# A change to a kernel

A Trainium2 kernel in raw Bass for eight cores. Each change is traced through the code before it is run; then its result is given, and at the end why.

## The inputs

From the reference program:

~~~python
kernel_name = 'mk_adaln_d1_jaxref_1024_6d6243'
~~~

The reference program's inputs, by name, type and shape, before any split over the cores:

~~~text
L0_attn_x: float32 [8, 4096, 1024]
L0_attn_k1: float32 [16, 1024]
L0_attn_k2: float32 [16, 1024]
L0_attn_k3: float32 [16, 1024]
L0_attn_a1: float32 [16, 64, 1]
L0_attn_a2: float32 [16, 64, 1]
L0_attn_b1: float32 [16, 64, 1]
L0_attn_b2: float32 [16, 64, 1]
L0_attn_c: float32 [16, 64, 1]
L0_attn_value_weight: float32 [16, 1024, 64]
L0_attn_output_weight: float32 [16, 1024, 64]
L0_ffn_routing_token: float32 [1024]
L0_ffn_light_gamma: float32 [1024]
L0_ffn_light_w1: float32 [1024, 512]
L0_ffn_light_b1: float32 [512]
L0_ffn_light_w2: float32 [512, 1024]
L0_ffn_light_b2: float32 [1024]
L0_ffn_heavy_gamma: float32 [1024]
L0_ffn_heavy_w1: float32 [1024, 4096]
L0_ffn_heavy_b1: float32 [4096]
L0_ffn_heavy_w2: float32 [4096, 1024]
L0_ffn_heavy_b2: float32 [1024]
L0_c: float32 [8, 1024]
L0_wmod: float32 [1024, 6144]
~~~

## The kernel

This version passes the check below. Parts that the changes do not touch are left out, as marked.

~~~python
import numpy as np
from contextlib import ExitStack
import concourse.bass as bass
import concourse.mybir as mybir
from concourse.bass_utils import run_bass_kernel_spmd
F32 = mybir.dt.float32
BF16 = mybir.dt.bfloat16
I32 = mybir.dt.int32
AF = mybir.ActivationFunctionType
ALU = mybir.AluOpType
AX = mybir.AxisListType
IOA = bass.IndirectOffsetOnAxis
B, N, D = 8, 4096, 1024
H = 16
NCH = 32
STR = 1028
NSUP = 1024
NG = NSUP // 128
NITER = 49
NBIS = 46
DH, DL = 4096, 512
BIGF = float(1 << 20)
PIH = 1.5707963267948966
NEARLY = 17
FIX_CHUNKS, FIX_PER = 7, 7
BIS_CHUNKS, BIS_PER = 16, 3
NXS = 8
MASK_CHUNK = FIX_CHUNKS + BIS_CHUNKS
class Count:
    def __init__(self):
        self.n = 0
    def up(self):
        self.n += 1
        return 1
SEMS = (
    "consts_sp", "consts_pool", "cvec", "wm0", "wm1", "wv", "k123", "ow", "rtok",
    "mod_out", "mod_in", "iota", "gb_row", "lb2", "hb2", "lb1", "lg", "hg", "lw1", "lw2",
    "onesq", "onesqb", "hw1", "hw2_0", "hw2_1", "hw2_2", "hw2_3", "scat0", "scat1", "scat2", "goff", "hb1",
    "xg0", "xg1", "y_add", "spill", "y0", "y1",
    "silu", "modmm", "modev", "modrow_a", "modrow_b", "mabs", "modfT", "modf", "modfb", "bc_mm", "bc_ev",
    "sbr_red", "sbr_mm", "sbr_ev", "bias_mm", "bias_ev", "folded", "trig_b", "sinu", "g12", "cosv", "pmm", "pev",
    "arena", "kcol",
    "negm", "stat1", "hbf", "hbf_used", "hTe", "xproj", "vals", "proj_read", "cr", "dx", "pe2x", "p2c", "p2e",
    "cv", "vals_read", "cum", "tot", "carry", "t1", "den_read", "rden", "num", "outbf", "outbf_used", "oTe", "oproj",
    "xm", "negm2", "stat2", "h2b", "stat3", "sred", "st2", "z2w",
    "dve", "act",
    "gb_mm", "gb_ev", "lb2g", "hb2g", "lwf", "es_in", "es", "rt_v", "rt_t", "rt_own", "dve2",
    "l_hbf", "l_tp", "l_hT", "l_w1", "l_gel", "l_tp2", "l_oT", "l_w2", "l_xo", "hw1f", "hw2f", "slots",
    "h_hbf", "h_tp", "h_hT", "h_w1", "h_gel", "h_tp2", "h_oT", "h_w2", "h_ev",
)
def build():
    nc = bass.Bass("TRN2", target_bir_lowering=False)
    T = {}
    S = {}
    with ExitStack() as ctx:
        _declare(nc, ctx, T)
        for name in SEMS:
            S[name] = ctx.enter_context(nc.semaphore(name))
        for k in range(NXS):
            S["x", k] = ctx.enter_context(nc.semaphore(f"x{k}"))
        with nc.Block() as block:
            @block.sync
            def _(e):
                sp_program(e, T, S)
            @block.scalar
            def _(e):
                act_program(e, T, S)
            @block.vector
            def _(e):
                dve_program(e, T, S, nc)
            @block.tensor
            def _(e):
                pe_program(e, T, S)
            @block.gpsimd
            def _(e):
                pool_program(e, T, S)
    return nc
def _declare(nc, ctx, T):
    def d(name, shape, dtype=F32, kind="ExternalInput"):
        T[name] = nc.dram_tensor(name, list(shape), dtype, kind=kind).ap()
    def sb(name, shape, dtype=F32):
        T[name] = ctx.enter_context(nc.sbuf_tensor(name, list(shape), dtype))[:]
    def ps(name, shape, dtype=F32):
        T[name] = ctx.enter_context(nc.psum_tensor(name, list(shape), dtype))[:]
    d("x_in", [N, D]); d("cvecF", [128, 8]); d("wmod", [D, 6 * D])
    d("WV", [D, D]); d("OW", [D, D]); d("K123", [D, 48])
    d("trigF", [128, 40])
    d("rtok", [1, D]); d("lgF", [128, 8]); d("hgF", [128, 8])
    d("lw1", [D, DL]); d("lw2", [DL, D]); d("hw1", [D, DH]); d("hw2", [DH, D])
    d("lb1", [1, DL]); d("lb2", [1, D]); d("hb1", [1, DH]); d("hb2", [1, D])
    d("c_U", [128, 128]); d("c_id", [128, 128])
    d("c_ones1", [1, 128]); d("c_ones2", [128, 128])
    d("c_rs", [4, 3 * 128]); d("c_oh3", [128, 9])
    d("c_rrow", [128, 128]); d("c_ncrow", [128, NCH]); d("c_iotaw", [128, NCH * 8], I32)
    d("y", [N, D], kind="ExternalOutput")
    d("d_mod", [1, 6 * D], kind="Internal")
    d("d_x", [N, STR], kind="Internal")
    d("d_goff", [NSUP, 8], I32, kind="Internal")
    ps("pVA", [128, 512]); ps("pVB", [128, 512]); ps("pX", [128, 512])
    ps("pCA", [128, 512]); ps("pCB", [128, 512]); ps("pCR", [128, 512])
    ps("pT", [128, 1024], BF16); ps("pTOT", [128, 512])
    sb("x", [128, NCH * STR])
    sb("WVb", [128, 8 * 1024], BF16)
    sb("OWb", [128, 8 * 1024], BF16)
    sb("K123b", [128, 8 * 48], BF16)
    sb("Ub", [128, 128], BF16)
    sb("idb", [128, 128], BF16)
    sb("ones1b", [1, 128], BF16); sb("ones1f", [1, 128], F32)
    sb("rsb", [4, 3 * 128], BF16); sb("oh3b", [128, 9], BF16)
    sb("biasrow", [1, 1072], BF16)
    sb("CB1b", [128, 1024]); sb("SBb", [128, 1024]); sb("Rb", [128, 1024])
    sb("carry_acc", [4, 512])
    sb("cvt", [128, 1024], BF16)
    sb("sbr_col", [128, 1])
    sb("p1s", [128, 512]); sb("p2s", [128, 512])
    sb("s_sb", [128, NCH]); sb("es", [128, NCH])
    sb("hbf", [128, 1024], BF16); sb("hT", [128, 1024], BF16)
    sb("crbf", [128, 16], BF16)
    sb("carry", [4, 512], BF16)
    sb("big1", [128, 2048])
    sb("outbf", [128, 1024], BF16); sb("outT", [128, 1024], BF16)
    sb("cp1", [128, 16]); sb("cpc", [128, 16]); sb("dxc", [128, 32]); sb("dx", [128, 32])
    sb("p2c", [128, 16]); sb("p2e", [128, 16]); sb("pe2x", [128, 16])
    sb("den", [128, 16]); sb("rden", [128, 16]); sb("dent", [128, 16])
    sb("bst", [128, 8]); sb("bcnt", [128, 1], BF16)
    sb("h2", [128, 1024])
    sb("tA", [128, 1]); sb("tB", [128, 1]); sb("tC", [128, 1]); sb("tD", [128, 1])
    sb("tE", [128, 1]); sb("tG", [128, 1]); sb("tH", [128, 1])
    sb("r0", [1, 8]); sb("kcol", [128, 6])
    x = T["x"]
    base = NEARLY * STR
    def xv(off, nfloat):
        assert off + nfloat <= (NCH - NEARLY) * STR, (off, nfloat)
        return x[:, base + off: base + off + nfloat]
    T["v_g1"] = xv(0, 1024)
    T["v_g2"] = xv(1024, 1024)
    T["v_sv"] = xv(2048, 256)
    T["v_cvv"] = xv(2304, 256)
    T["v_su"] = xv(2560, 128)
    T["v_cu"] = xv(2688, 128)
    T["v_rr"] = xv(2816, 128)
    T["v_ncr"] = xv(2944, 32)
    T["v_wpc"] = (xv(3072, 1024).bitcast(BF16), xv(4096, 1024).bitcast(BF16))
    T["v_GAb"] = xv(5120, 1024)
    T["v_row1"] = xv(6144, 1024)[0:1, :]
    T["v_row2"] = xv(7168, 1024)[0:1, :]
    T["v_stg"] = xv(8192, 128)[0:48, :]
    T["modrow"] = xv(8704, 6144)[0:1, :]
    T["modF"] = xv(14848, 48)
    T["modFb"] = xv(14896, 24).bitcast(BF16)
    T["trigp"] = xv(14920, 40)
    T["tF3"] = T["p2s"][:, 96:128]
    T["slot_i32"] = T["p2s"][:, 384:416].bitcast(I32)
    T["eqb"] = T["p2s"][:, 416:432].bitcast(BF16)
    T["supb"] = T["p2s"][:, 432:448].bitcast(BF16)
    T["rowP"] = T["p2s"][:, 448:480][0:1, :]
    T["rowQ"] = T["p2s"][:, 480:512][0:1, :]
    T["hb2gb"] = T["carry_acc"][:, 0:512].bitcast(BF16)[0:1, :]
    T["tF"] = T["p1s"][:, 416:448]
    T["tF2"] = T["p1s"][:, 448:480]
    T["t1v"] = T["big1"][:, 0:1024]
    T["t2v"] = T["big1"][:, 1024:2048]
    T["z2"] = T["big1"][:, 1024:2048]
    T["z2a"] = T["big1"][:, 0:1024]
    T["hb1bA"] = T["Rb"][:, 0:1024].bitcast(BF16)[0:1, :]
    T["hb1bB"] = T["big1"][:, 0:1024].bitcast(BF16)[0:1, :]
    T["iotaw"] = T["p1s"][:, 0:256].bitcast(I32)
    T["msk"] = T["p1s"][:, 256:288]
    T["gehi"] = T["p1s"][:, 288:320]
    T["eqm"] = T["p1s"][:, 320:352]
    T["msup"] = T["p1s"][:, 384:416]
    T["goff"] = T["p2s"][:, 0:NG * 8].bitcast(I32)
    T["lb1b"] = T["p2s"][:, 128:384].bitcast(BF16)[0:1, :]
    T["cvA"] = T["cvt"][:, 0:512]
    T["cvB"] = T["cvt"][:, 512:1024]
    T["GBb2"] = T["Rb"]
    T["lb2gb"] = T["biasrow"][0:1, 0:1024]
    T["v_lw1b"] = T["WVb"][:, 0:4096]
    T["v_lw2b"] = T["WVb"][:, 4096:8192]
    T["v_hw1b"] = x[:, 0:16384].bitcast(BF16)
    T["v_hw2b"] = x[:, 16448:32832].bitcast(BF16)
# ... lines 182 to 190 left out
    T["h_tps"] = (T["pT"], T["pTOTb"])
def xrow(T, c):
    return T["x"][:, c * STR: c * STR + 1024]
def pad(T, c, k):
    return T["x"][:, c * STR + 1024 + k: c * STR + 1024 + k + 1]
def heads(ap, n):
    return ap.rearrange("p (h a) -> p h a", h=n)
def per_head(ap, n):
    return ap.unsqueeze(2).to_broadcast([128, n, 64])
def sp_program(e, T, S):
# ... lines 201 to 205 left out
    for c in range(NEARLY):
        if c >= NXS:
            e.wait_ge(S["x", c % NXS], 16 * (c // NXS))
        e.dma_start(xrow(T, c), T["x_in"][c * 128:(c + 1) * 128, :]).then_inc(S["x", c % NXS], 16)
    e.wait_ge(S["modrow_a"], 2)
    e.wait_ge(S["modrow_b"], 2)
# ... lines 212 to 216 left out
    for c in range(NEARLY, NCH):
        if c >= NXS:
            e.wait_ge(S["x", c % NXS], 16 * (c // NXS))
        e.dma_start(xrow(T, c), T["x_in"][c * 128:(c + 1) * 128, :]).then_inc(S["x", c % NXS], 16)
    for c in range(NCH):
        e.wait_ge(S["st2"], c + 1)
        e.dma_start(T["d_x"][c * 128:(c + 1) * 128, :],
                    T["x"][:, c * STR:(c + 1) * STR]).then_inc(S["spill"], 16)
    e.wait_ge(S["sred"], NCH)
    e.dma_start(T["Rb"][0:1, 0:1024], T["d_mod"][0:1, 5120:6144]).then_inc(S["gb_row"], 16)
    e.dma_start(T["h2"][0:1, 0:1024], T["lb2"]).then_inc(S["lb2"], 16)
    e.dma_start(T["dx"][:, 0:8], T["lgF"]).then_inc(S["lg"], 16)
    e.dma_start(T["dx"][:, 8:16], T["hgF"]).then_inc(S["hg"], 16)
    e.dma_start(T["iotaw"], T["c_iotaw"]).then_inc(S["iota"], 16)
    e.wait_ge(S["oproj"], NCH)
# ... lines 232 to 246 left out
def pool_program(e, T, S):
# ... lines 248 to 267 left out
    for c in range(NCH):
        e.wait_ge(S["t1"], c + 1)
        e.tensor_tensor(T["t1v"], T["t1v"], T["t2v"], ALU.add).then_inc(S["num"], 1)
        e.wait_ge(S["num"], c + 1)
        e.wait_ge(S["rden"], c + 1)
        if c > 0:
            e.wait_ge(S["outbf_used"], c)
        e.tensor_tensor(heads(T["outbf"], 16), heads(T["t1v"], 16), per_head(T["rden"], 16),
                        ALU.mult).then_inc(S["outbf"], 1)
    e.wait_ge(S["sred"], NCH)
    e.dma_start(T["lb1b"], T["lb1"]).then_inc(S["lb1"], 16)
    e.wait_ge(S["vals"], NCH)
    e.dma_start(T["v_lw1b"].rearrange("p (s o) -> p s o", s=8),
                T["lw1"].rearrange("(s p) o -> p s o", p=128)).then_inc(S["lw1"], 16)
# ... lines 282 to 308 left out
    def gather(g):
        if g >= 2:
            e.wait_ge(S["h_hbf"], g - 1)
        e.indirect_dma_start(T["xg"][g % 2], None, T["d_x"],
                             IOA(T["goff"][:, g * 8: g * 8 + 1], 0)).then_inc(S[f"xg{g % 2}"], 16)
    for g in range(NG):
        gather(g)
        if g > 0:
# ... lines 317 to 319 left out
            e.indirect_dma_start(T["y"], IOA(T["goff"][:, (g - 1) * 8: (g - 1) * 8 + 1], 0),
                                 T["h_f"][(g - 1) % 2], None, compute_op=ALU.add).then_inc(S["y_add"], 16)
    e.wait_ge(S["h_ev"], NG)
    e.wait_ge(S["y_add"], 16 * (NG - 1))
    e.indirect_dma_start(T["y"], IOA(T["goff"][:, (NG - 1) * 8: (NG - 1) * 8 + 1], 0),
                         T["h_f"][(NG - 1) % 2], None, compute_op=ALU.add).then_inc(S["y_add"], 16)
def act_program(e, T, S):
    act = Count()
    mr = T["modrow"]
    row1, row2 = T["v_row1"], T["v_row2"]
    e.wait_ge(S["cvec"], 16)
    e.activation(T["hbf"][:, 0:8], T["h2"][:, 0:8], AF.Silu).then_inc(S["silu"], 1)
    for q in range(3):
        e.wait_ge(S["modmm"], 8 * (q + 1))
        for g, bank in enumerate(("pVA", "pVB", "pX", "pCA")):
            e.copy(mr[:, q * 2048 + g * 512: q * 2048 + (g + 1) * 512],
                   T[bank][0:1, :]).then_inc(S["modev"], 1)
    e.wait_ge(S["modev"], 8)
    e.sign(row1, mr[:, 2048:3072]).then_inc(S["mabs"], 1)
    e.activation(row2, mr[:, 2048:3072], AF.Abs).then_inc(S["mabs"], 1)
    e.wait_ge(S["modev"], 12)
    e.wait_ge(S["modrow_a"], 2)
    e.sign(row1, mr[:, 5120:6144]).then_inc(S["mabs"], 1)
    e.activation(row2, mr[:, 5120:6144], AF.Abs).then_inc(S["mabs"], 1)
    e.wait_ge(S["mod_in"], 16)
    e.activation(T["hT"][0:48, 0:128], T["v_stg"], AF.Copy).then_inc(S["modfT"], 1)
    e.wait_ge(S["modfT"], 2)
    e.copy(T["modF"], T["pT"][:, 0:48]).then_inc(S["modf"], 1)
    e.wait_ge(S["modf"], 1)
    e.copy(T["modFb"], T["modF"]).then_inc(S["modfb"], 1)
    for k, dst in enumerate(("CB1b", "SBb", "Rb", "v_GAb")):
        for hcol in range(2):
            e.wait_ge(S["bc_mm"], 2 * k + hcol + 1)
            e.copy(T[dst][:, hcol * 512:(hcol + 1) * 512], T["pVB"]).then_inc(S["bc_ev"], 1)
    e.wait_ge(S["sbr_mm"], 1)
    e.copy(T["sbr_col"], T["pVB"][:, 0:1]).then_inc(S["sbr_ev"], 1)
    for grp, (lo, hi) in enumerate(((0, 512), (512, 1024), (1024, 1072))):
        e.wait_ge(S["bias_mm"], grp + 1)
        e.copy(T["biasrow"][:, lo:hi], T["pCB"][0:1, 0:hi - lo]).then_inc(S["bias_ev"], 1)
    tg = T["trigp"]
    e.wait_ge(S["consts_sp"], 64)
    e.wait_ge(S["trig_b"], 1)
    e.wait_ge(S["kcol"], 1)
    n = 0
    for ser in range(2):
        acol = tg[:, 16 * ser: 16 * ser + 8]
        bcol = tg[:, 16 * ser + 8: 16 * ser + 16]
        bpi = T["dx"] if ser == 0 else T["dxc"]
        pdst = T["p1s"] if ser == 0 else T["p2s"]
        for k in range(8):
            if n > 0:
                e.wait_ge(S["g12"], n)
            e.activation(T["v_su"], T["v_rr"], AF.Sin, scale=acol[:, k:k + 1]).then_inc(S["sinu"], 1)
            e.activation(T["v_cu"], T["v_rr"], AF.Sin, bias=T["kcol"][:, 0:1],
                         scale=acol[:, k:k + 1]).then_inc(S["sinu"], 1)
            e.activation(T["v_sv"][:, k * 32:(k + 1) * 32], T["v_ncr"], AF.Sin,
                         bias=bcol[:, k:k + 1], scale=acol[:, k:k + 1])
            e.activation(T["v_cvv"][:, k * 32:(k + 1) * 32], T["v_ncr"], AF.Sin,
                         bias=bpi[:, k:k + 1], scale=acol[:, k:k + 1]).then_inc(S["cosv"], 1)
            n += 1
            for hh in range(2):
                h = 2 * k + hh
                e.wait_ge(S["pmm"], 16 * ser + h + 1)
                e.copy(pdst[:, h * 32:(h + 1) * 32], T["pX"][:, 0:32]).then_inc(S["pev"], 1)
    def second_norm(c):
        e.wait_ge(S["negm2"], c + 1)
        if c > 0:
            e.wait_ge(S["sred"], c)
        e.activation(T["z2a"], xrow(T, c), AF.Square, bias=T["tE"][:, 0:1],
                     accum_out=T["tG"][:, 0:1]).then_inc(S["act"], act.up())
        e.wait_ge(S["act"], act.n)
        e.activation(T["tG"], T["tG"], AF.Ln, scale=T["kcol"][:, 1:2],
                     bias=T["kcol"][:, 2:3]).then_inc(S["act"], act.up())
        e.wait_ge(S["act"], act.n)
        e.activation(T["tG"], T["tG"], AF.Exp, scale=T["kcol"][:, 3:4]).then_inc(S["stat2"], 1)
        e.wait_ge(S["h2b"], c + 1)
        e.activation(T["z2a"], T["h2"], AF.Square, accum_out=T["tH"][:, 0:1]).then_inc(S["act"], act.up())
        e.wait_ge(S["act"], act.n)
        e.activation(T["tH"], T["tH"], AF.Ln, bias=T["kcol"][:, 4:5]).then_inc(S["act"], act.up())
        e.wait_ge(S["act"], act.n)
        e.activation(T["tH"], T["tH"], AF.Exp, scale=T["kcol"][:, 3:4],
                     bias=T["kcol"][:, 5:6]).then_inc(S["stat3"], 1)
    def copy_out(c):
        e.wait_ge(S["outbf_used"], c + 1)
        if c > 0:
            e.wait_ge(S["oproj"], c)
        e.copy(T["outT"], T["pT"]).then_inc(S["oTe"], 1)
    for c in range(NCH):
        e.wait_ge(S["negm"], c + 1)
        if c > 0:
            e.wait_ge(S["hbf_used"], c)
        e.activation(T["hbf"], xrow(T, c), AF.Square, bias=T["tB"][:, 0:1],
                     accum_out=T["tC"][:, 0:1]).then_inc(S["act"], act.up())
        e.wait_ge(S["act"], act.n)
        e.activation(T["tC"], T["tC"], AF.Ln, scale=T["kcol"][:, 1:2],
                     bias=T["kcol"][:, 2:3]).then_inc(S["act"], act.up())
        e.wait_ge(S["act"], act.n)
        e.activation(T["tC"], T["tC"], AF.Exp, scale=T["kcol"][:, 3:4]).then_inc(S["stat1"], 1)
        e.wait_ge(S["hbf_used"], c + 1)
        if c > 0:
            e.wait_ge(S["vals"], c)
        e.copy(T["hT"], T["pT"]).then_inc(S["hTe"], 1)
        if c > 0:
            copy_out(c - 1)
        e.wait_ge(S["proj_read"], c + 1)
        if c > 0:
            e.wait_ge(S["tot"], c)
            e.wait_ge(S["rden"], c)
        e.activation(T["crbf"], T["cpc"], AF.Exp).then_inc(S["cr"], 1)
        e.activation(T["dx"], T["dxc"], AF.Exp).then_inc(S["dx"], 1)
        e.wait_ge(S["p2c"], c + 1)
        e.activation(T["p2e"], T["p2c"], AF.Exp).then_inc(S["p2e"], 1)
        if c > 0:
            second_norm(c - 1)
    copy_out(NCH - 1)
    second_norm(NCH - 1)
    for hcol in range(2):
        e.wait_ge(S["gb_mm"], hcol + 1)
        e.copy(T["GBb2"][:, hcol * 512:(hcol + 1) * 512], T["pX"]).then_inc(S["gb_ev"], 1)
    e.wait_ge(S["es_in"], 1)
    e.activation(T["es"], T["tF"], AF.Exp).then_inc(S["es"], 1)
    for c in range(NCH):
        e.wait_ge(S["l_tp"], c + 1)
        if c > 0:
            e.wait_ge(S["l_w1"], c)
        e.copy(T["hT"], T["pT"]).then_inc(S["l_hT"], 1)
        e.wait_ge(S["l_w1"], c + 1)
        e.activation(T["outbf"][:, 0:512], T["pVA"], AF.Gelu).then_inc(S["l_gel"], 1)
        e.wait_ge(S["l_tp2"], c + 1)
        if c > 0:
            e.wait_ge(S["l_w2"], c)
        e.copy(T["outT"][:, 0:512], T["pT"][:, 0:512]).then_inc(S["l_oT"], 1)
    for g in range(NG):
        e.wait_ge(S["h_tp"], g + 1)
        if g >= 2:
            e.wait_ge(S["h_w1"], 4 * (g - 1))
        e.copy(T["h_hT"][g % 2], T["pTOTb"]).then_inc(S["h_hT"], 1)
        for p in range(4):
            k = 4 * g + p
            e.wait_ge(S["h_w1"], k + 1)
            if k >= 2:
                e.wait_ge(S["h_tp2"], k - 1)
            for hcol in range(2):
                e.activation(T["h_gob"][p % 2][:, hcol * 512:(hcol + 1) * 512],
                             T["h_w1ps"][p % 2][hcol], AF.Gelu).then_inc(S["h_gel"], 1)
def routing_dve(e, T, S, nc):
    own = Count()
    tp = Count()
    bst = T["bst"]
    def count(src):
        with nc.allow_low_precision(reason="integer chunk counts, exact in bf16"):
            return e.reduce_sum(T["bcnt"], src, axis=AX.X)
    def shifts():
        for sft in (1, 2, 4, 8, 16):
            e.wait_ge(S["rt_own"], own.n)
            e.tensor_tensor(T["rowQ"][:, sft:NCH], T["rowP"][:, sft:NCH], T["rowP"][:, 0:NCH - sft], ALU.add)
            e.tensor_copy(T["rowQ"][:, 0:sft], T["rowP"][:, 0:sft]).then_inc(S["rt_own"], own.up())
            e.wait_ge(S["rt_own"], own.n)
            e.tensor_copy(T["rowP"], T["rowQ"]).then_inc(S["rt_own"], own.up())
        e.wait_ge(S["rt_own"], own.n)
# ... lines 480 to 482 left out
    for i in range(NITER):
        e.tensor_single_scalar(T["tF"], T["es"], bst[:, 5:6], ALU.min).then_inc(S["rt_own"], own.up())
        e.wait_ge(S["rt_own"], own.n)
        e.reduce_sum(bst[:, 6:7], T["tF"], axis=AX.X).then_inc(S["rt_v"], 1)
        tp.up()
        e.wait_ge(S["rt_t"], tp.n)
# ... lines 489 to 495 left out
    for i in range(NBIS):
        e.tensor_tensor(bst[:, 2:3], bst[:, 0:1], bst[:, 1:2], ALU.add).then_inc(S["rt_own"], own.up())
        e.wait_ge(S["rt_own"], own.n)
        e.tensor_scalar(bst[:, 2:3], bst[:, 2:3], 0.5, None, ALU.mult).then_inc(S["rt_own"], own.up())
# ... lines 500 to 505 left out
        e.tensor_scalar(bst[:, 3:4], T["pX"][:, 4:5], 1024.0, None, ALU.is_ge)
        e.tensor_tensor(bst[:, 4:5], bst[:, 2:3], bst[:, 0:1], ALU.subtract).then_inc(S["rt_own"], own.up())
        e.wait_ge(S["rt_own"], own.n)
        e.scalar_tensor_tensor(bst[:, 0:1], bst[:, 4:5], bst[:, 3:4], bst[:, 0:1],
                               ALU.mult, ALU.add).then_inc(S["rt_own"], own.up())
        e.wait_ge(S["rt_own"], own.n)
        e.tensor_tensor(bst[:, 4:5], bst[:, 1:2], bst[:, 2:3], ALU.subtract).then_inc(S["rt_own"], own.up())
        e.wait_ge(S["rt_own"], own.n)
        e.scalar_tensor_tensor(bst[:, 1:2], bst[:, 4:5], bst[:, 3:4], bst[:, 2:3],
                               ALU.mult, ALU.add).then_inc(S["rt_own"], own.up())
        e.wait_ge(S["rt_own"], own.n)
        yield
    e.tensor_single_scalar(T["gehi"], T["tF2"], bst[:, 1:2], ALU.is_ge)
    e.tensor_single_scalar(T["tF3"], T["tF2"], bst[:, 0:1], ALU.is_ge).then_inc(S["rt_own"], own.up())
    e.wait_ge(S["rt_own"], own.n)
    e.tensor_tensor(T["eqm"], T["tF3"], T["gehi"], ALU.subtract).then_inc(S["rt_own"], own.up())
    count(T["gehi"]).then_inc(S["rt_v"], 1)
    tp.up()
    e.wait_ge(S["rt_t"], tp.n)
    e.wait_ge(S["rt_own"], own.n)
    e.tensor_scalar(bst[:, 7:8], T["pX"][:, 4:5], -1.0, 1024.0, ALU.mult, ALU.add)
    e.tensor_copy(T["eqb"], T["eqm"]).then_inc(S["rt_v"], 1)
    tp.up()
    e.wait_ge(S["rt_t"], tp.n)
    e.tensor_copy(T["rowP"], T["pX"][0:1, 64:96]).then_inc(S["rt_own"], own.up())
    shifts()
    e.tensor_tensor(T["rowP"], T["rowP"], T["pX"][0:1, 64:96], ALU.subtract).then_inc(S["rt_v"], 1)
    tp.up()
    e.wait_ge(S["rt_t"], tp.n)
    e.tensor_tensor(T["tF3"], T["pX"][:, 32:64], T["eqm"], ALU.subtract).then_inc(S["rt_own"], own.up())
    e.wait_ge(S["rt_own"], own.n)
    e.tensor_single_scalar(T["tF3"], T["tF3"], bst[:, 7:8], ALU.is_lt).then_inc(S["rt_own"], own.up())
    e.wait_ge(S["rt_own"], own.n)
    e.tensor_tensor(T["tF3"], T["tF3"], T["eqm"], ALU.mult).then_inc(S["rt_own"], own.up())
    e.wait_ge(S["rt_own"], own.n)
    e.tensor_tensor(T["msk"], T["gehi"], T["tF3"], ALU.add).then_inc(S["rt_own"], own.up())
    e.wait_ge(S["rt_own"], own.n)
    e.tensor_copy(T["supb"], T["msk"]).then_inc(S["rt_v"], 1)
# ... lines 544 to 546 left out
    shifts()
    e.tensor_tensor(T["rowP"], T["rowP"], T["pX"][0:1, 64:96], ALU.subtract).then_inc(S["rt_v"], 1)
    tp.up()
    e.wait_ge(S["rt_t"], tp.n)
    e.tensor_tensor(T["tF3"], T["pX"][:, 32:64], T["msk"], ALU.subtract).then_inc(S["rt_own"], own.up())
    e.wait_ge(S["rt_own"], own.n)
    e.scalar_tensor_tensor(T["tF"], T["msk"], -BIGF, T["tF3"], ALU.mult, ALU.add).then_inc(S["rt_own"], own.up())
    e.wait_ge(S["rt_own"], own.n)
    e.tensor_scalar(T["tF"], T["tF"], BIGF, None, ALU.add).then_inc(S["rt_own"], own.up())
    e.wait_ge(S["rt_own"], own.n)
    e.tensor_copy(T["slot_i32"], T["tF"]).then_inc(S["slots"], 1)
# ... lines 558 to 586 left out
def routing_steps(c):
    if c < FIX_CHUNKS:
        return FIX_PER
    if c < MASK_CHUNK:
        return min(BIS_PER, NBIS - BIS_PER * (c - FIX_CHUNKS))
    return 1 if c == MASK_CHUNK else 0
def dve_program(e, T, S, nc):
    dve = Count()
    mr = T["modrow"]
    row1, row2 = T["v_row1"], T["v_row2"]
    for i, v in enumerate((PIH, 1.0 / D, 1e-5, -0.5, 1e-24, 3.4657359027997265)):
        m = e.memset(T["kcol"][:, i:i + 1], v)
    m.then_inc(S["kcol"], 1)
    for c in range(NEARLY):
        e.wait_ge(S["x", c % NXS], 16 * (c // NXS + 1))
        e.memset(T["x"][:, c * STR + 1024: (c + 1) * STR], 0.0)
    e.wait_ge(S["modev"], 4)
    e.tensor_scalar(mr[:, 1024:2048], mr[:, 1024:2048], 1.0, None, ALU.add).then_inc(S["modrow_a"], 1)
    e.wait_ge(S["mabs"], 2)
    e.tensor_scalar(row2, row2, 0.25, None, ALU.max).then_inc(S["dve"], dve.up())
    e.wait_ge(S["dve"], dve.n)
    e.tensor_mul(mr[:, 2048:3072], row1, row2).then_inc(S["modrow_a"], 1)
    e.wait_ge(S["modev"], 12)
    e.tensor_scalar(mr[:, 4096:5120], mr[:, 4096:5120], 1.0, None, ALU.add).then_inc(S["modrow_b"], 1)
    e.wait_ge(S["mabs"], 4)
    e.tensor_scalar(row2, row2, 0.25, None, ALU.max).then_inc(S["dve"], dve.up())
    e.wait_ge(S["dve"], dve.n)
    e.tensor_mul(mr[:, 5120:6144], row1, row2).then_inc(S["modrow_b"], 1)
    e.wait_ge(S["rtok"], 16)
    e.wait_ge(S["modrow_b"], 2)
    e.tensor_mul(row2, mr[:, 3072:4096], row1).then_inc(S["dve"], dve.up())
    e.wait_ge(S["dve"], dve.n)
    e.reduce_sum(T["r0"][:, 0:1], row2, axis=AX.X).then_inc(S["sbr_red"], 1)
    e.wait_ge(S["bias_ev"], 3)
    e.wait_ge(S["modf"], 1)
    e.wait_ge(S["wv"], 16)
    for s in range(8):
        w = T["WVb"][:, s * 1024:(s + 1) * 1024]
        e.tensor_scalar(w, w, T["modF"][:, 8 + s: 9 + s], None, ALU.mult)
    e.wait_ge(S["k123"], 16)
    for s in range(8):
        w = T["K123b"][:, s * 48:(s + 1) * 48]
        e.tensor_scalar(w, w, T["modF"][:, 8 + s: 9 + s], None, ALU.mult).then_inc(S["folded"], 1)
    e.wait_ge(S["ow"], 16)
    e.wait_ge(S["bc_ev"], 8)
    for s in range(8):
        w = T["OWb"][:, s * 1024:(s + 1) * 1024]
        e.tensor_tensor(w, w, T["v_GAb"], ALU.mult).then_inc(S["folded"], 1)
    tg = T["trigp"]
    e.wait_ge(S["consts_sp"], 64)
    e.tensor_scalar(T["dx"][:, 0:8], tg[:, 8:16], PIH, None, ALU.add)
    e.tensor_scalar(T["dxc"][:, 0:8], tg[:, 24:32], PIH, None, ALU.add).then_inc(S["trig_b"], 1)
    for ser in range(2):
        for k in range(8):
            n = 8 * ser + k
            if ser == 1:
                e.wait_ge(S["pev"], 2 * n)
            e.wait_ge(S["sinu"], 2 * n + 1)
            e.tensor_scalar(T["v_g1"][:, k * 128:(k + 1) * 128], T["v_su"], tg[:, 32 + k:33 + k], None, ALU.mult)
            e.wait_ge(S["sinu"], 2 * n + 2)
            e.tensor_scalar(T["v_g2"][:, k * 128:(k + 1) * 128], T["v_cu"], tg[:, 32 + k:33 + k],
                            None, ALU.mult).then_inc(S["g12"], 1)
    e.wait_ge(S["pev"], 32)
    e.wait_ge(S["sbr_ev"], 1)
    e.wait_ge(S["modfb"], 1)
    e.wait_ge(S["folded"], 16)
    e.engine_nop().then_inc(S["arena"], 1)
    for c in range(NEARLY, NCH):
        e.wait_ge(S["x", c % NXS], 16 * (c // NXS + 1))
        e.memset(T["x"][:, c * STR + 1024: (c + 1) * STR], 0.0)
    e.memset(T["carry"], 0.0)
    e.memset(T["carry_acc"], 0.0).then_inc(S["carry"], 1)
    def first_norm(c):
        e.wait_ge(S["x", c % NXS], 16 * (c // NXS + 1))
        e.reduce_sum(T["tA"], xrow(T, c), axis=AX.X).then_inc(S["dve"], dve.up())
        e.wait_ge(S["dve"], dve.n)
        e.tensor_scalar(T["tB"], T["tA"], -1.0 / D, None, ALU.mult).then_inc(S["negm"], 1)
        e.wait_ge(S["stat1"], c + 1)
        e.wait_ge(S["negm"], c + 1)
        e.tensor_scalar(T["hbf"], xrow(T, c), T["tB"][:, 0:1], T["tC"][:, 0:1],
                        ALU.add, ALU.mult).then_inc(S["hbf"], 1)
    def running_sums(c):
        e.wait_ge(S["tot"], c + 1)
        e.wait_ge(S["carry"], c + 1)
        e.tensor_tensor(T["carry_acc"][0:3, :], T["carry_acc"][0:3, :], T["pTOT"][0:3, :],
                        ALU.add).then_inc(S["dve"], dve.up())
        e.wait_ge(S["dve"], dve.n)
        e.tensor_copy(T["carry"][0:3, :], T["carry_acc"][0:3, :]).then_inc(S["carry"], 1)
        if c > 0:
            e.wait_ge(S["outbf"], c)
            e.wait_ge(S["sred"], c)
        e.wait_ge(S["pe2x"], c + 1)
        e.tensor_tensor(heads(T["t1v"][:, 0:512], 8), heads(T["pCA"], 8),
                        per_head(T["pe2x"][:, 0:8], 8), ALU.mult)
        e.tensor_tensor(heads(T["t1v"][:, 512:1024], 8), heads(T["pCB"], 8),
                        per_head(T["pe2x"][:, 8:16], 8), ALU.mult).then_inc(S["t1"], 1)
        e.tensor_tensor(T["den"], T["pCR"][:, 0:16], T["pe2x"], ALU.mult).then_inc(S["den_read"], 1)
        e.wait_ge(S["den_read"], c + 1)
        e.tensor_tensor(T["dent"], T["den"], T["dx"][:, 0:16], ALU.add).then_inc(S["dve"], dve.up())
        e.wait_ge(S["dve"], dve.n)
        e.reciprocal(T["rden"], T["dent"]).then_inc(S["rden"], 1)
    def projections(c):
        e.wait_ge(S["xproj"], c + 1)
        e.tensor_tensor(T["cp1"], T["pCA"][:, 0:16], T["p1s"][:, c::NCH], ALU.add).then_inc(S["dve"], dve.up())
        e.wait_ge(S["dve"], dve.n)
        e.tensor_scalar(T["cpc"], T["cp1"], -20.0, 20.0, ALU.max, ALU.min)
        e.tensor_scalar(T["dxc"], T["pCA"][:, 16:48], -20.0, 20.0, ALU.max, ALU.min).then_inc(S["proj_read"], 1)
        e.tensor_scalar(T["p2c"], T["p2s"][:, c::NCH], -20.0, 20.0, ALU.max, ALU.min).then_inc(S["p2c"], 1)
        e.wait_ge(S["p2e"], c + 1)
        e.wait_ge(S["dx"], c + 1)
        e.tensor_mul(T["pe2x"], T["p2e"], T["dx"][:, 16:32]).then_inc(S["pe2x"], 1)
        e.wait_ge(S["vals"], c + 1)
        e.wait_ge(S["cr"], c + 1)
        e.tensor_tensor(heads(T["cvA"], 8), heads(T["pVA"], 8), per_head(T["crbf"][:, 0:8], 8), ALU.mult)
        e.tensor_tensor(heads(T["cvB"], 8), heads(T["pVB"], 8), per_head(T["crbf"][:, 8:16], 8),
                        ALU.mult).then_inc(S["cv"], 1)
        if c > 0:
            e.wait_ge(S["num"], c)
        e.tensor_tensor(heads(T["t2v"][:, 0:512], 8), heads(T["pVA"], 8),
                        per_head(T["dx"][:, 0:8], 8), ALU.mult)
        e.tensor_tensor(heads(T["t2v"][:, 512:1024], 8), heads(T["pVB"], 8),
                        per_head(T["dx"][:, 8:16], 8), ALU.mult).then_inc(S["vals_read"], 1)
    def second_norm(c):
        xc = xrow(T, c)
        e.wait_ge(S["oproj"], c + 1)
        e.tensor_tensor(xc[:, 0:512], xc[:, 0:512], T["pX"], ALU.add)
        e.tensor_tensor(xc[:, 512:1024], xc[:, 512:1024], T["pCR"], ALU.add).then_inc(S["xm"], 1)
        e.wait_ge(S["xm"], c + 1)
        e.reduce_sum(T["tD"], xc, axis=AX.X).then_inc(S["dve"], dve.up())
        e.wait_ge(S["dve"], dve.n)
        e.tensor_scalar(T["tE"], T["tD"], -1.0 / D, None, ALU.mult).then_inc(S["negm2"], 1)
        e.wait_ge(S["stat2"], c + 1)
        e.tensor_copy(pad(T, c, 0), T["tG"])
        e.wait_ge(S["negm2"], c + 1)
        e.tensor_copy(pad(T, c, 1), T["tE"])
        e.tensor_scalar(T["z2a"], xc, T["tE"][:, 0:1], T["tG"][:, 0:1], ALU.add, ALU.mult).then_inc(S["z2w"], 1)
        e.wait_ge(S["z2w"], c + 1)
        e.tensor_tensor(T["h2"], T["z2a"], T["CB1b"], ALU.mult).then_inc(S["dve"], dve.up())
        e.wait_ge(S["dve"], dve.n)
        e.tensor_tensor(T["h2"], T["h2"], T["SBb"], ALU.add).then_inc(S["h2b"], 1)
        e.wait_ge(S["stat3"], c + 1)
        e.tensor_copy(pad(T, c, 2), T["tH"]).then_inc(S["st2"], 1)
        e.wait_ge(S["h2b"], c + 1)
        e.tensor_tensor(T["z2a"], T["h2"], T["Rb"], ALU.mult).then_inc(S["dve"], dve.up())
        e.wait_ge(S["dve"], dve.n)
        e.reduce_sum(T["tD"], T["z2a"], axis=AX.X).then_inc(S["sred"], 1)
        e.wait_ge(S["sred"], c + 1)
        e.tensor_tensor(T["s_sb"][:, c:c + 1], T["tD"], T["sbr_col"], ALU.add).then_inc(S["dve"], dve.up())
    for c in range(NCH):
        first_norm(c)
        if c > 0:
            running_sums(c - 1)
        projections(c)
        if c > 0:
            second_norm(c - 1)
    running_sums(NCH - 1)
    second_norm(NCH - 1)
    e.wait_ge(S["lb2"], 16)
    e.wait_ge(S["gb_ev"], 2)
    e.tensor_tensor(T["lb2gb"], T["h2"][0:1, 0:1024], T["GBb2"][0:1, 0:1024], ALU.mult).then_inc(S["lb2g"], 1)
    e.wait_ge(S["dve"], dve.n)
    e.tensor_scalar(T["tF"], T["s_sb"], 64.0, None, ALU.min).then_inc(S["es_in"], 1)
    e.wait_ge(S["hb2"], 16)
    e.tensor_tensor(T["hb2gb"], T["h2"][0:1, 0:1024], T["GBb2"][0:1, 0:1024], ALU.mult).then_inc(S["hb2g"], 1)
    e.wait_ge(S["lw1"], 16)
    e.wait_ge(S["lg"], 16)
    for s in range(8):
        w = T["v_lw1b"][:, s * 512:(s + 1) * 512]
        e.tensor_scalar(w, w, T["dx"][:, s:s + 1], None, ALU.mult)
    e.wait_ge(S["lw2"], 16)
    for s in range(4):
        w = T["v_lw2b"][:, s * 1024:(s + 1) * 1024]
        e.tensor_tensor(w, w, T["GBb2"], ALU.mult).then_inc(S["lwf"], 1)
    e.wait_ge(S["hb2g"], 1)
    routing = routing_dve(e, T, S, nc)
    for c in range(NCH):
        for _ in range(routing_steps(c)):
            next(routing, None)
        xc = xrow(T, c)
        z = T["t1v"] if c % 2 == 0 else T["t2v"]
        e.tensor_tensor(T["den"][:, 0:1], pad(T, c, 0), pad(T, c, 2), ALU.mult).then_inc(S["dve2"], 1)
        e.wait_ge(S["dve2"], 3 * c + 1)
        if c >= 2:
            e.wait_ge(S["y0" if c % 2 == 0 else "y1"], 16 * (c // 2))
        e.tensor_scalar(z, xc, pad(T, c, 1), T["den"][:, 0:1], ALU.add, ALU.mult).then_inc(S["dve2"], 1)
        e.wait_ge(S["dve2"], 3 * c + 2)
        e.tensor_tensor(T["h2"], z, T["CB1b"], ALU.mult).then_inc(S["dve2"], 1)
        e.wait_ge(S["dve2"], 3 * c + 3)
        if c > 0:
            e.wait_ge(S["l_tp"], c)
        e.scalar_tensor_tensor(T["hbf"], T["SBb"], pad(T, c, 2), T["h2"],
                               ALU.mult, ALU.add).then_inc(S["l_hbf"], 1)
        e.wait_ge(S["l_w2"], c + 1)
        e.tensor_tensor(z[:, 0:512], xc[:, 0:512], T["pCA"], ALU.add)
        e.tensor_tensor(z[:, 512:1024], xc[:, 512:1024], T["pCB"], ALU.add).then_inc(S["l_xo"], 1)
        if 17 <= c <= 24:
            s = c - 17
# ... lines 784 to 786 left out
            w = T["v_hw1b"][:, s * 4096:(s + 1) * 4096]
            e.tensor_scalar(w, w, T["dx"][:, 8 + s: 9 + s], None, ALU.mult).then_inc(S["hw1f"], 1)
    for p in range(4):
        e.wait_ge(S[f"hw2_{p}"], 16)
# ... lines 791 to 794 left out
    def prepare(g):
# ... lines 796 to 801 left out
        e.tensor_scalar(T["z2"], xg[:, 0:1024], xg[:, 1025:1026], T["rden"][:, 0:1],
                        ALU.add, ALU.mult).then_inc(S["dve2"], 1)
        e.wait_ge(S["dve2"], 3 * NCH + 3 * g + 2)
        e.tensor_tensor(T["h2"], T["z2"], T["CB1b"], ALU.mult).then_inc(S["dve2"], 1)
        e.wait_ge(S["dve2"], 3 * NCH + 3 * g + 3)
        if g > 0:
            e.wait_ge(S["h_tp"], g)
        e.scalar_tensor_tensor(T["hbf"], T["SBb"], xg[:, 1026:1027], T["h2"],
                               ALU.mult, ALU.add).then_inc(S["h_hbf"], 1)
    for g in range(NG):
        prepare(g)
# ... lines 813 to 824 left out
def pe_program(e, T, S):
    e.wait_ge(S["silu"], 1)
    for q in range(3):
        for s8 in range(8):
# ... lines 829 to 832 left out
            for g, bank in enumerate(("pVA", "pVB", "pX", "pCA")):
                m = e.matmul(T[bank][0:1, :], T["hbf"][:, s8:s8 + 1],
                             T["v_wpc"][k % 2][:, g * 512:(g + 1) * 512], start=(s8 == 0), stop=(s8 == 7))
            m.then_inc(S["modmm"], 1)
# ... lines 837 to 879 left out
    def cumulate(c):
        e.wait_ge(S["cv"], c + 1)
        e.wait_ge(S["carry"], c + 1)
        e.wait_ge(S["proj_read"], c + 1)
        e.matmul(T["pCA"], T["Ub"], T["cvA"], start=True, stop=False)
        e.matmul(T["pCA"], T["rsb"][:, 0:128], T["carry"], start=False, stop=True)
# ... lines 886 to 895 left out
    def project(c):
        e.wait_ge(S["hbf"], c + 1)
        if c >= 2:
            e.wait_ge(S["oTe"], c - 1)
        elif c == 1:
            e.wait_ge(S["hTe"], c)
        for j in range(8):
            m = e.transpose(T["pT"][:, j * 128:(j + 1) * 128], T["hbf"][:, j * 128:(j + 1) * 128], T["idb"])
        m.then_inc(S["hbf_used"], 1)
        e.wait_ge(S["hTe"], c + 1)
        if c > 0:
            e.wait_ge(S["t1"], c)
# ... lines 908 to 911 left out
        e.matmul(T["pCA"][:, 0:48], T["ones1b"], T["biasrow"][:, 1024:1072],
                 start=False, stop=True).then_inc(S["xproj"], 1)
        for j in range(8):
            e.matmul(T["pVA"], T["hT"][:, j * 128:(j + 1) * 128],
# ... lines 916 to 919 left out
        e.matmul(T["pVB"], T["ones1b"], T["biasrow"][:, 512:1024],
                 start=False, stop=True).then_inc(S["vals"], 1)
    def out_project(c):
        e.wait_ge(S["outbf"], c + 1)
# ... lines 924 to 960 left out
    for c in range(NCH):
# ... lines 962 to 966 left out
        for j in range(8):
            m = e.transpose(T["pT"][:, j * 128:(j + 1) * 128], T["hbf"][:, j * 128:(j + 1) * 128], T["idb"])
        m.then_inc(S["l_tp"], 1)
        e.wait_ge(S["l_hT"], c + 1)
# ... lines 971 to 990 left out
    def hb1slice(p):
        if p < 2:
            return T["hb1bA"][:, p * 1024:(p + 1) * 1024]
        return T["hb1bB"][:, (p - 2) * 1024:(p - 1) * 1024]
# ... lines 995 to 1034 left out
    for g in range(NG):
# ... lines 1036 to 1038 left out
        for j in range(8):
            m = e.transpose(T["pTOTb"][:, j * 128:(j + 1) * 128], T["hbf"][:, j * 128:(j + 1) * 128], T["idb"])
        m.then_inc(S["h_tp"], 1)
        e.wait_ge(S["h_hT"], g + 1)
# ... lines 1043 to 1049 left out
def _host_inputs(inputs, core):
# ... lines 1051 to 1056 left out
    WV = vw.transpose(1, 0, 2).reshape(D, H * 64)
    OW = ow.transpose(0, 2, 1).reshape(H * 64, D)
    K123 = np.concatenate([k1.T, k2.T, k3.T], axis=1)
    def fmaj(v):
        return f(np.asarray(v, np.float32).reshape(8, 128).T)
    def hpf(v):
        v = np.asarray(v, np.float32).reshape(H, 64)
        out = np.empty((128, 8), np.float32)
        for k in range(8):
            out[0:64, k] = v[2 * k]
            out[64:128, k] = v[2 * k + 1]
        return out
    trigF = np.concatenate([hpf(inputs["L0_attn_a1"]), hpf(inputs["L0_attn_b1"]),
                            hpf(inputs["L0_attn_a2"]), hpf(inputs["L0_attn_b2"]),
                            hpf(inputs["L0_attn_c"])], axis=1)
    r = (np.arange(128, dtype=np.float64) / (N - 1)).astype(np.float32)
    cg = ((128.0 * np.arange(NCH, dtype=np.float64)) / (N - 1)).astype(np.float32)
# ... lines 1074 to 1080 left out
    return {
# ... lines 1082 to 1104 left out
        "c_ncrow": f(np.broadcast_to(cg, (128, NCH)).copy()),
        "c_iotaw": f(np.repeat(tok[:, :, None], 8, axis=2).reshape(128, NCH * 8)),
    }
def kernel(**inputs):
    nc = build()
    in_maps = [_host_inputs(inputs, core) for core in range(B)]
    res = run_bass_kernel_spmd(nc, in_maps, core_ids=list(range(B)))
    out = np.stack([np.asarray(res.results[i]["y"]) for i in range(B)], axis=0)
    return out.astype(np.float32)
~~~

## The check

Each version is built for the chip and then run in the instruction-level simulator with its race detector on. The run must end, and the outputs must be finite and agree with the reference within bounds. A version can fail by a data race, a semaphore race, a deadlock, NaN or inf, wrong values, a read of memory that it has not written, or a refusal by the build. The simulator fills memory that was never written with NaN and refuses most reads of bytes that still belong to an earlier tile. The race detector takes semaphore waits and drains, with what follows from them, as order. Queue order serves between TensorE's matmuls and transposes, except in the row-tile case below; on another engine it does not order a compute instruction's write after an earlier compute instruction's read, whatever the distance. It also counts as data races, when nothing orders them, two engines on one PSUM bank and 32-partition quadrant, reads included; two matmuls from different row tiles of one tiling mode into one bank and quadrant; and two Pool instructions in which different Q7 cores both read or both write the same 16 partitions, the cores being counted from each operand's start partition. A wait on an engine's compute instruction covers its earlier compute instructions. Most reads of SBUF or PSUM bytes last written under another tensor's name are refused, padding included.

## Change 1, to the kernel above

~~~diff
--- before.py
+++ after.py
@@ -40,7 +40,7 @@
     "silu", "modmm", "modev", "modrow_a", "modrow_b", "mabs", "modfT", "modf", "modfb", "bc_mm", "bc_ev",
     "sbr_red", "sbr_mm", "sbr_ev", "bias_mm", "bias_ev", "folded", "trig_b", "sinu", "g12", "cosv", "pmm", "pev",
     "arena", "kcol",
-    "negm", "stat1", "hbf", "hbf_used", "hTe", "xproj", "vals", "proj_read", "cr", "dx", "pe2x", "p2c", "p2e",
+    "negm", "stat1", "var2", "hbf", "hbf_used", "hTe", "xproj", "vals", "proj_read", "cr", "dx", "pe2x", "p2c", "p2e",
     "cv", "vals_read", "cum", "tot", "carry", "t1", "den_read", "rden", "num", "outbf", "outbf_used", "oTe", "oproj",
     "xm", "negm2", "stat2", "h2b", "stat3", "sred", "st2", "z2w",
     "dve", "act",
@@ -127,6 +127,8 @@
     sb("tA", [128, 1]); sb("tB", [128, 1]); sb("tC", [128, 1]); sb("tD", [128, 1])
     sb("tE", [128, 1]); sb("tG", [128, 1]); sb("tH", [128, 1])
     sb("r0", [1, 8]); sb("kcol", [128, 6])
+    T["bn1"] = T["bn2"] = T["dent"][:, 0:12]
+    T["mv1"] = T["mv2"] = T["dent"][:, 12:14]
     x = T["x"]
     base = NEARLY * STR
     def xv(off, nfloat):
@@ -382,17 +384,13 @@
                 e.wait_ge(S["pmm"], 16 * ser + h + 1)
                 e.copy(pdst[:, h * 32:(h + 1) * 32], T["pX"][:, 0:32]).then_inc(S["pev"], 1)
     def second_norm(c):
-        e.wait_ge(S["negm2"], c + 1)
-        if c > 0:
-            e.wait_ge(S["sred"], c)
-        e.activation(T["z2a"], xrow(T, c), AF.Square, bias=T["tE"][:, 0:1],
-                     accum_out=T["tG"][:, 0:1]).then_inc(S["act"], act.up())
-        e.wait_ge(S["act"], act.n)
-        e.activation(T["tG"], T["tG"], AF.Ln, scale=T["kcol"][:, 1:2],
-                     bias=T["kcol"][:, 2:3]).then_inc(S["act"], act.up())
+        e.wait_ge(S["var2"], c + 1)
+        e.activation(T["tG"], T["tD"], AF.Ln, bias=T["kcol"][:, 2:3]).then_inc(S["act"], act.up())
         e.wait_ge(S["act"], act.n)
         e.activation(T["tG"], T["tG"], AF.Exp, scale=T["kcol"][:, 3:4]).then_inc(S["stat2"], 1)
         e.wait_ge(S["h2b"], c + 1)
+        if c > 0:
+            e.wait_ge(S["sred"], c)
         e.activation(T["z2a"], T["h2"], AF.Square, accum_out=T["tH"][:, 0:1]).then_inc(S["act"], act.up())
         e.wait_ge(S["act"], act.n)
         e.activation(T["tH"], T["tH"], AF.Ln, bias=T["kcol"][:, 4:5]).then_inc(S["act"], act.up())
@@ -405,16 +403,6 @@
             e.wait_ge(S["oproj"], c)
         e.copy(T["outT"], T["pT"]).then_inc(S["oTe"], 1)
     for c in range(NCH):
-        e.wait_ge(S["negm"], c + 1)
-        if c > 0:
-            e.wait_ge(S["hbf_used"], c)
-        e.activation(T["hbf"], xrow(T, c), AF.Square, bias=T["tB"][:, 0:1],
-                     accum_out=T["tC"][:, 0:1]).then_inc(S["act"], act.up())
-        e.wait_ge(S["act"], act.n)
-        e.activation(T["tC"], T["tC"], AF.Ln, scale=T["kcol"][:, 1:2],
-                     bias=T["kcol"][:, 2:3]).then_inc(S["act"], act.up())
-        e.wait_ge(S["act"], act.n)
-        e.activation(T["tC"], T["tC"], AF.Exp, scale=T["kcol"][:, 3:4]).then_inc(S["stat1"], 1)
         e.wait_ge(S["hbf_used"], c + 1)
         if c > 0:
             e.wait_ge(S["vals"], c)
@@ -658,13 +646,20 @@
     e.memset(T["carry_acc"], 0.0).then_inc(S["carry"], 1)
     def first_norm(c):
         e.wait_ge(S["x", c % NXS], 16 * (c // NXS + 1))
-        e.reduce_sum(T["tA"], xrow(T, c), axis=AX.X).then_inc(S["dve"], dve.up())
+        xc = xrow(T, c)
+        e.bn_stats(T["bn1"][:, 0:6], xc[:, 0:512])
+        e.bn_stats(T["bn1"][:, 6:12], xc[:, 512:1024]).then_inc(S["dve"], dve.up())
         e.wait_ge(S["dve"], dve.n)
-        e.tensor_scalar(T["tB"], T["tA"], -1.0 / D, None, ALU.mult).then_inc(S["negm"], 1)
+        e.bn_aggr(T["mv1"], T["bn1"]).then_inc(S["dve"], dve.up())
+        e.wait_ge(S["dve"], dve.n)
+        e.tensor_copy(T["tB"], T["mv1"][:, 0:1])
+        e.tensor_copy(T["tA"], T["mv1"][:, 1:2]).then_inc(S["negm"], 1)
         e.wait_ge(S["stat1"], c + 1)
         e.wait_ge(S["negm"], c + 1)
-        e.tensor_scalar(T["hbf"], xrow(T, c), T["tB"][:, 0:1], T["tC"][:, 0:1],
-                        ALU.add, ALU.mult).then_inc(S["hbf"], 1)
+        if c > 0:
+            e.wait_ge(S["hbf_used"], c)
+        e.tensor_scalar(T["hbf"], xc, T["tB"][:, 0:1], T["tC"][:, 0:1],
+                        ALU.subtract, ALU.mult).then_inc(S["hbf"], 1)
     def running_sums(c):
         e.wait_ge(S["tot"], c + 1)
         e.wait_ge(S["carry"], c + 1)
@@ -712,9 +707,13 @@
         e.tensor_tensor(xc[:, 0:512], xc[:, 0:512], T["pX"], ALU.add)
         e.tensor_tensor(xc[:, 512:1024], xc[:, 512:1024], T["pCR"], ALU.add).then_inc(S["xm"], 1)
         e.wait_ge(S["xm"], c + 1)
-        e.reduce_sum(T["tD"], xc, axis=AX.X).then_inc(S["dve"], dve.up())
+        e.bn_stats(T["bn2"][:, 0:6], xc[:, 0:512])
+        e.bn_stats(T["bn2"][:, 6:12], xc[:, 512:1024]).then_inc(S["dve"], dve.up())
         e.wait_ge(S["dve"], dve.n)
-        e.tensor_scalar(T["tE"], T["tD"], -1.0 / D, None, ALU.mult).then_inc(S["negm2"], 1)
+        e.bn_aggr(T["mv2"], T["bn2"]).then_inc(S["dve"], dve.up())
+        e.wait_ge(S["dve"], dve.n)
+        e.tensor_copy(T["tD"], T["mv2"][:, 1:2]).then_inc(S["var2"], 1)
+        e.tensor_scalar(T["tE"], T["mv2"][:, 0:1], -1.0, None, ALU.mult).then_inc(S["negm2"], 1)
         e.wait_ge(S["stat2"], c + 1)
         e.tensor_copy(pad(T, c, 0), T["tG"])
         e.wait_ge(S["negm2"], c + 1)
~~~

### Trace

1. The hunks in order.
   - `SEMS`: adds "var2".
   - `_declare`: adds views `bn1`/`bn2` = `dent[:, 0:12]` and `mv1`/`mv2` = `dent[:, 12:14]`. No new allocation.
   - ACT `second_norm`: drops the wait on `negm2`, the Square pass into `z2a` and the first Ln. A new Ln reads `tD` after `var2`. The `sred` wait moves below `h2b`.
   - ACT main loop: ten lines go, among them the waits on `negm` and `hbf_used` (at c), a Square into `hbf` with `accum_out` `tC`, Ln on `tC`, and Exp on `tC` with its `stat1` increment.
   - DVE `first_norm`: `bn_stats` twice, `bn_aggr`, copies into `tB` and `tA`; a wait on `hbf_used`; ADD becomes SUBTRACT.
   - DVE `second_norm`: the same statistics into `bn2`/`mv2`, a copy into `tD` with `var2`, and `tE` = -mean with `negm2`.

2. New views, shapes and operands. `dent` is `sb("dent", [128, 16])`; columns 0:12 and 12:14 lie inside its 16. Each `bn_stats` reads 512 fp32 from SBUF and writes 6 columns; 0:6 and 6:12 are disjoint. `bn_aggr` reads 12 columns and writes 2. All operands are fp32 in SBUF on the Vector engine and start at partition 0. The views come from the same tensor handle as `dent`, so the name under which bytes are written and read is the same. `T["dent"]` exists when the views are formed, since its `sb` line stands above. No refusal shows here.

3. First trip of `first_norm(0)` on DVE. It waits for `x` slot 0 at 16 * (0 // 8 + 1) = 16, met by the SP load. Two `bn_stats` run, the second increments `dve`, and `e.wait_ge(S["dve"], dve.n)` covers both, because a wait on a compute instruction covers its engine's earlier compute instructions. `bn_aggr` increments `dve` and is waited on. The copies give `tB` = mean and `tA` = variance, and `negm` becomes 1. The Trainium skill's VectorE page says a same-engine read after a write is not made safe by the pipeline drain; the `dve` waits supply the order here.

4. The next line of `first_norm(0)` is the unchanged `e.wait_ge(S["stat1"], c + 1)`, that is `stat1` >= 1. Question: who raises `stat1` now? In the earlier text the only printed increment is `e.activation(T["tC"], T["tC"], AF.Exp, scale=T["kcol"][:, 3:4]).then_inc(S["stat1"], 1)`, at the head of the ACT chunk loop. The hunk that deletes ten lines removes exactly this line, together with Square and Ln. No added line in the diff carries `stat1` except in the semaphore list.

5. Could the added ACT work stand in for it? In ACT `second_norm` the Exp increments `stat2`, the new Ln increments `act`, and the last Exp increments `stat3`. None touches `stat1`, and none reads `tA`, the variance copy that `first_norm` now prepares. Nothing printed reads `tA` any more, and nothing printed writes `tC`, which the normalising `tensor_scalar` still takes as a multiplier. So the Ln/Exp pair that should follow the variance is absent from the ACT loop.

6. Could an omitted line raise `stat1`? Parts of `pool_program`, `sp_program`, `front` and others are left out, and their content is not guessed at. The diff does not touch them. In the version before, ACT raised `stat1` once per chunk against a wait of c + 1, which a further per-chunk increment elsewhere would have made meetable early. The printed lines give no source.

7. State of each queue with DVE at `stat1` >= 1 and `stat1` = 0.
   - ACT, after the trigonometric series, enters its loop at c = 0 with `e.wait_ge(S["hbf_used"], c + 1)`, needing 1.
   - PE `project(0)` waits `hbf` >= 1 before the transposes that end in `m.then_inc(S["hbf_used"], 1)`.
   - `hbf` is raised only by the DVE `tensor_scalar` standing behind the `stat1` wait.
   - Pool's loop waits `t1` >= 1, raised by `running_sums(0)`, later on the DVE queue.
   - SP, after its loads, waits `st2` >= 1, raised by DVE `second_norm(0)`.
   All five stand still. DVE depends on an increment that no printed instruction makes, and the others depend on DVE. No middle or last trip is reached.

8. Does anything fail earlier? Before chunk 0 the code is unchanged: modulation, folding, the series, `arena`. The new lines reached before the stall are the statistics and two copies of step 3. `tB` and `tA` have no earlier reader in the loop. ACT no longer reads `tB`, so no other engine conflicts. `dent` has no earlier user in the first trip. The data path up to the stall is ordered.

9. Order of `dent` on later trips, were they reached. `reciprocal` reads `dent` in `running_sums(c-1)`; `projections(c)` then waits on `dx` and `p2e`. ACT's loop at c waits `rden` >= c before its `crbf` and `dx` Exps, so the `dx` wait covers the reciprocal before `second_norm(c-1)` writes `bn2`. In `second_norm` the reads of `mv2` end at `negm2`, on which DVE waits before proceeding, so the next `first_norm` writes `bn1` after them. These close.

10. Order of `tD` and `z2a`. DVE raises `var2` with the copy into `tD`; ACT's Ln reads it and raises `act`, then Exp raises `stat2`; DVE waits `stat2` before its later `reduce_sum` rewrites `tD`. The ACT Square into `z2a` waits `h2b`, which follows DVE's read of `z2a`, and `sred` >= c. The scale 1/D is rightly gone from the Ln, since `bn_aggr` gives a variance already divided. `tE` holds the negative mean, so ADD in the `z2a` line matches.

11. Sign in `first_norm`: `tB` is now the positive mean with `ALU.subtract`, which agrees. The value in `tC` would be unwritten memory, but that read lies behind the `stat1` wait.

12. Weighing. The lost `stat1` increment is certain on every schedule and comes at the first chunk. The read of never-written `tC` lies behind it and is not reached. The forecast is that the run stops with DVE at `stat1` and every other engine waiting behind it: a hang, found when the simulator can make no progress.

Verdict before the run: it deadlocks (chance of passing: 2 in 100).

### Result

The version deadlocked.

~~~text
DeadlockException: Deadlock detected!
simulate(): machine quiescent with 5 timeline(s) still parked — deadlock:
  Core 0: DVE is stuck at I-1842 (EventSemaphore, just before kernel.py:661): stat1 (Sem164) is 0 and must be >= 1. Nothing found on this core adds to it.
  Core 0: ACT is stuck at I-462 (EventSemaphore, just before kernel.py:409): hbf_used (Sem167) is 0 and must be >= 1. PE I-6236 (Matmult, kernel.py:902) would add 1, but comes 8 instructions after I-6228, where PE is stuck; 31 more instructions would add to it.
  Core 0: PL is stuck at I-11886 (EventSemaphore, just before kernel.py:272): t1 (Sem182) is 0 and must be >= 1. DVE I-1879 (TensorTensor, kernel.py:676) would add 1, but comes 37 instructions after I-1842, where DVE is stuck; 31 more instructions would add to it.
  Core 0: SP is stuck at I-114 (EventSemaphore, just before kernel.py:225): st2 (Sem196) is 0 and must be >= 1. DVE I-1922 (TensorCopy, kernel.py:727) would add 1, but comes 80 instructions after I-1842, where DVE is stuck; 31 more instructions would add to it.
  Core 0: PE is stuck at I-6228 (EventSemaphore, just before kernel.py:902): hbf (Sem166) is 0 and must be >= 1. DVE I-1844 (TensorScalarPtr, kernel.py:661) would add 1, but comes 2 instructions after I-1842, where DVE is stuck; 31 more instructions would add to it.
~~~

## Trying a fix

Steps 4, 5 and 7 found it: DVE is parked at `stat1` (Sem164), 0 against 1, with no adder, and ACT, PE, Pool and SP wait behind it. The repair turns variance `tA` into `tC` on ACT and raises `stat1` once per chunk.

~~~diff
--- before.py
+++ after.py
@@ -404,4 +404,8 @@
         e.copy(T["outT"], T["pT"]).then_inc(S["oTe"], 1)
     for c in range(NCH):
+        e.wait_ge(S["negm"], c + 1)
+        e.activation(T["tC"], T["tA"], AF.Ln, bias=T["kcol"][:, 2:3]).then_inc(S["act"], act.up())
+        e.wait_ge(S["act"], act.n)
+        e.activation(T["tC"], T["tC"], AF.Exp, scale=T["kcol"][:, 3:4]).then_inc(S["stat1"], 1)
         e.wait_ge(S["hbf_used"], c + 1)
         if c > 0:
~~~

`negm` orders the copy into `tA` before Ln and the previous chunk's read of `tC` before its rewrite; `stat1` orders Exp before the normalisation and Ln before the next `tA`. The count is one per chunk. Ln takes no 1/D, because `tA` is already a variance. The remaining risk is a hidden race on the shared `dent` views or in left-out lines; the printed waits close those orders, so a pass is likely. Chance of passing: 88 in 100.

The patched version passed the check.

The run confirms that the restored Ln and Exp end the stall and that the checked values agree; the patched version was not run on a chip. The patch cures the fault: `stat1` rises after `tC` is written, and `tC` comes from the variance in `tA`. It adds no order beyond that data path and keeps the change whole, with the two Square passes over the chunk's row and the 1/D scale still gone; the Square over `h2` stays, as in the kernel before.

## Why change 1 failed

A wait whose count no instruction supplies never ends; the rule comes from the code and the message. Before the change, the Exp on `tC` at the head of ACT's chunk loop supplied the count once per chunk.

On a chip it would hang too: the Trainium skill's page on debugging hangs names unsatisfiable semaphore waits as a usual cause.

The trace in hindsight. The forecast was right. Steps 4 and 5 decided it, and step 7's stalls agree with the message engine by engine.

Step 6 names `front`, which no printed line shows. Step 9 is incomplete: its route through `projections` does not cover the last trip, where `second_norm(NCH - 1)` follows `running_sums(NCH - 1)` directly. There Pool's wait on `rden` before raising `outbf`, PE's wait on `outbf` in `out_project` and DVE's wait on `oproj` give the order, as far as the printed lines show.

Step 6 left the omitted lines open; the message settles that nothing on the core raises `stat1`. The unwritten `tC` of steps 5 and 11 was not reached, and the patched version writes it. That version's pass also bears out steps 9 to 11 on the orders and signs behind the stall, for the schedule that was run.

To carry over. When a change moves a statistic from one engine to another and deletes the old block, list every semaphore increment and buffer write in that block. For each one whose wait or reader survives, find the new line that supplies it.
